# A change to a kernel

A Trainium2 kernel in raw Bass. Each change is traced through the code before it is run; then its result is given, and at the end why.

## The inputs

From the reference program:

~~~python
kernel_name = 'mk_macaron_d4_jaxref_r8_7e680e'
~~~

The reference program's inputs, by name, type and shape:

~~~text
L0_attn_x: float32 [4, 1024, 128]
L0_attn_Wq: float32 [128, 128]
L0_attn_Wk: float32 [128, 128]
L0_attn_Wv: float32 [128, 128]
L0_attn_Wfc: float32 [128, 128]
L0_ffn_router_w: float32 [8, 128]
L0_ffn_w1: float32 [8, 512, 128]
L0_ffn_b1: float32 [8, 512]
L0_ffn_w2: float32 [8, 128, 512]
L0_ffn_b2: float32 [8, 128]
L1_attn_w_qkv: float32 [128, 384]
L1_attn_w_out: float32 [128, 128]
L1_attn_b_out: float32 [128]
L1_ffn_w_gate: int32 [384, 128]
L1_ffn_w_up: int32 [384, 128]
L1_ffn_w_down: int32 [128, 384]
L2_attn_Wq: float32 [128, 128]
L2_attn_bq: float32 [128]
L2_attn_Wk: float32 [128, 128]
L2_attn_bk: float32 [128]
L2_attn_Wv: float32 [128, 128]
L2_attn_bv: float32 [128]
L2_attn_gamma: float32 []
L2_ffn_router_w: float32 [128, 8]
L2_ffn_router_b: float32 [8]
L2_ffn_w1: float32 [8, 128, 512]
L2_ffn_b1: float32 [8, 512]
L2_ffn_w2: float32 [8, 512, 128]
L2_ffn_b2: float32 [8, 128]
L3_attn_time_maa_x: float32 [128]
L3_attn_time_maa_w: float32 [128]
L3_attn_time_maa_k: float32 [128]
L3_attn_time_maa_v: float32 [128]
L3_attn_time_maa_r: float32 [128]
L3_attn_time_maa_g: float32 [128]
L3_attn_time_maa_w1: float32 [128, 160]
L3_attn_time_maa_w2: float32 [5, 32, 128]
L3_attn_time_decay: float32 [128]
L3_attn_time_decay_w1: float32 [128, 64]
L3_attn_time_decay_w2: float32 [64, 128]
L3_attn_time_faaaa: float32 [16, 8]
L3_attn_W_r: float32 [128, 128]
L3_attn_W_k: float32 [128, 128]
L3_attn_W_v: float32 [128, 128]
L3_attn_W_g: float32 [128, 128]
L3_attn_W_o: float32 [128, 128]
L3_attn_ln_gamma: float32 [128]
L3_attn_ln_beta: float32 [128]
L3_ffn_W_r: float32 [128, 128]
L3_ffn_W_k: float32 [128, 128]
L3_ffn_W_v: float32 [128, 128]
L3_ffn_mu_r: float32 [128]
L3_ffn_mu_k: float32 [128]
~~~

## The kernel

This version passes the check below. Parts that the changes do not touch are left out, as marked.

~~~python
from contextlib import ExitStack
import numpy as np
import concourse.bass as bass
import concourse.mybir as mybir
F32 = mybir.dt.float32
BF16 = mybir.dt.bfloat16
I32 = mybir.dt.int32
U32 = mybir.dt.uint32
ALU = mybir.AluOpType
ACT = mybir.ActivationFunctionType
AX = mybir.AxisListType
P = 128
B, S, D = 4, 1024, 128
T = B * S
CH = 512
# ... lines 16 to 32 left out
def need(eng, sem, count):
    if isinstance(count, int) and count <= 0:
        return
    eng.wait_ge(sem, count)
# ... lines 37 to 66 left out
def open_net(nc, st, ins):
    n = Net()
    n.ins = ins
    def sb(name, shape, dt=F32):
        return st.enter_context(nc.sbuf_tensor(name, shape, dt))
# ... lines 72 to 109 left out
class Norm:
    def __init__(self, nc, st, net, tag, dest, route, across=False, settled=False, joint=False, deep=False):
        self.across, self.settled, self.joint = across, settled, joint
        def sb(name, shape, dt=F32):
            return st.enter_context(nc.sbuf_tensor(f"{tag}_norm_{name}", shape, dt))
# ... lines 115 to 138 left out
        if route:
            self.own_route = sem("dve_route_step")
            self.lg, self.eq, self.one1, self.one2, self.lg2, self.mask, self.at = (
                sb(k, [P, TPC, E]) for k in ("logits", "equal", "one_hot1", "one_hot2", "logits2", "mask", "at"))
# ... lines 143 to 158 left out
    def view(self, t, c, width=D):
        if self.across:
            return t[:].rearrange("p (b n d) -> p b n d", b=B, d=width)[:, :, bass.ds(c, 1), :].rearrange(
# ... lines 162 to 167 left out
    def tile_at(self, c, i):
        return i * (NTT // B) + c if self.across else c * TPC + i
    def view3(self, t, c):
        if self.across:
            return t.rearrange("p (b n) r -> p b n r", b=B)[:, :, c, :]
# ... lines 173 to 220 left out
        ins = self.nc.scalar.activation(rows[:, i, :], x[:, i, :], ACT.Identity,
                                        bias=self.small(self.shifts, c)[:, i:i + 1],
                                        scale=self.rstd_at(c)[:, i:i + 1])
# ... lines 224 to 271 left out
    def place(self, dve, c):
# ... lines 273 to 279 left out
        own.then(nc.vector.tensor_tensor(self.at[:], self.rbank[:, P:P + TPC * E].rearrange("p (t e) -> p t e", e=E),
                                         region0, ALU.add))
        own.wait()
        own.then(nc.vector.tensor_tensor(self.rows2[:, :, 0, :], self.at[:], self.one1[:], ALU.mult))
        own.then(nc.vector.tensor_tensor(self.rows2[:, :, 1, :], self.at[:], self.one2[:], ALU.mult))
# ... lines 285 to 377 left out
    def turn(self, pe, c):
# ... lines 379 to 382 left out
        for i in range(TPC):
            s = slice(i * P, (i + 1) * P)
# ... lines 385 to 456 left out
def every_sequence(body):
    for b in range(B):
# ... lines 459 to 467 left out
    ins = net.ins
    return [(net.w1, ins[layer + "_w1"]), (net.bs, ins[layer + "_bs"]), (net.w2, ins[layer + "_w2"])]
def load_stage(nc, net, router):
    ins = net.ins
# ... lines 472 to 580 left out
def moe_stage(nc, net, tag, layer, func, dest):
    with Scope(nc) as st:
# ... lines 583 to 688 left out
        def _(dve):
            def bias(i, at):
                need(dve, hs_ready, i - 1)
                dve.wait_ge(hid_ready, i + 1)
                b1 = bcast(biases[:, bass.ds(at, FC)].rearrange("p (f a) -> p f a", a=1), [P, FC, P])
# ... lines 694 to 698 left out
            def prepare_y(i, at):
# ... lines 700 to 704 left out
                nc.vector.tensor_scalar(gb[:, i % 2, :], biases[:, bass.ds(at + FC, D)], gate_of(i), None,
# ... lines 706 to 718 left out
            at = {}
            for s in range(SLOTS + 2):
                if s < SLOTS:
                    if s % GROUP == 0:
                        at[s // GROUP] = slot_values(dve, net.slot_b, s, (E - 1) * BCOLS)
                    bias(s, at[s // GROUP][s % GROUP])
                if 1 <= s <= SLOTS:
                    prepare_y(s - 1, at[(s - 1) // GROUP][(s - 1) % GROUP])
# ... lines 727 to 746 left out
H = 16
HD = D // H
class Part:
    def __init__(self, nc, st, tag):
        self.nc, self.st, self.tag = nc, st, tag
    def sb(self, name, shape, dt=F32):
        return self.st.enter_context(self.nc.sbuf_tensor(f"{self.tag}_{name}", shape, dt))
# ... lines 754 to 783 left out
def head_mix_stage(nc, net, tag, src, dest, router):
    with Scope(nc) as st:
# ... lines 786 to 801 left out
        def coming(n, step):
            c, i = divmod(n, TPC)
# ... lines 804 to 817 left out
        def _(pe):
# ... lines 819 to 840 left out
            def turn_mixed(c):
# ... lines 842 to 844 left out
                for i in range(TPC):
                    s = slice(i * P, (i + 1) * P)
                    ins = nc.tensor.transpose(y_bank[:, s], mixed_tiles[:, c % 2, s], net.ident[:])
                ins.then_inc(mix_turned, 1)
            def project(c):
                pe.wait_ge(mixT_kept, c + 1)
                for i in range(TPC):
                    s = slice(i * P, (i + 1) * P)
# ... lines 853 to 856 left out
            for n in range(-3, NTT):
                c, i = divmod(n, TPC)
# ... lines 859 to 887 left out
        def _(act):
            def keep(n):
                at = D if is_summed(n) else 2 * D
                act.wait_ge(qkv_ready, n + 1)
                need(act, mixed, n - KV + 1)
                nc.scalar.activation(kv[:, n % KV, :], qkv_bank[n % 2][:, at:at + 2 * D], ACT.Copy).then_inc(kv_kept, 1)
# ... lines 894 to 908 left out
            for n in range(-3, NTT):
                c, i = divmod(n, TPC)
# ... lines 911 to 972 left out
        def _(dve):
            STEPS = 3
            chain = Chain(dve, own, 0)
            def times_keys(n):
                dve.wait_ge(kv_kept, n + 1)
                need(dve, s_ready, n - QK + 1)
                at = D if is_summed(n) else 0
                shape = [P, HD, H, H]
                q, k = grid(qkv_bank[n % 2][:, 0:D], H), grid(kv[:, n % KV, at:at + D], H)
# ... lines 982 to 998 left out
            def scale(n):
                c, i = divmod(n, TPC)
# ... lines 1001 to 1025 left out
            for n in range(-3, NTT):
                c, i = divmod(n, TPC)
# ... lines 1028 to 1244 left out
HPB = S // CH
TPB = S // P
# ... lines 1247 to 1251 left out
GROUP_ROWS = P // 2
QRING = 4
HRING = 2 * QRING
LEAD = 2
MROWS = 3
VCOL = 32
HEADS_SUMMED = 3
SUM_COLS = HEADS_SUMMED * (HD + 1)
def slot(t, h, start, rows):
    at = (h // 2 % 2) * GROUP_ROWS + start
    return t[at:at + rows, (h // 4 * 2 + h % 2) % QRING, :]
NLOADS = len(Q_RUNS) + len(K_RUNS)
def load_head(net, sp, q_parts, k_parts, b, h):
    for parts, t, runs in ((q_parts, net.Q, Q_RUNS), (k_parts, net.K, K_RUNS)):
        for at, count, p, step in runs:
            rows = parts[p:p + (count if step else 1), h * HD:(h + 1) * HD, b * S:(b + 1) * S]
            sp.dma_start(slot(t, h, at * HD, count * HD),
                         rows if step else rows.broadcast_to([count, HD, S])).then_inc(net.heads_loaded[h % HRING], 16)
def rope_stage(nc, net, tag, src, q_parts, k_parts):
    with Scope(nc) as st:
# ... lines 1272 to 1277 left out
        set_up, heads_clear, qk_ready, v_ready, turned = (
            part.sem(k) for k in ("set_up", "heads_clear", "qk_ready", "v_ready", "turned"))
# ... lines 1280 to 1282 left out
        stored = [part.sem(f"parts_stored{hf}") for hf in range(HPB)]
        block = st.block()
        def batches(eng, body):
            for c in range(NCH):
                body(c, c // HPB, c % HPB)
        @block.sync
        def _(sp):
            def body(c, b, hf):
# ... lines 1291 to 1293 left out
                        sp.dma_start(dst[p, :, c * CH:(c + 1) * CH], split[w][:, hf, p, :]).then_inc(stored[hf], 16)
                if c == HPB - 1:
                    for n in range(HPB):
                        sp.wait_ge(stored[n], 16 * 2 * NPART)
                    sp.wait_ge(heads_clear, 1)
                if c >= HPB - 1 and c - HPB + 1 < HRING - 1:
                    load_head(net, sp, q_parts, k_parts, 0, c - HPB + 1)
            batches(sp, body)
            for hf in range(HPB):
                sp.wait_ge(stored[hf], 16 * 2 * NPART * B)
        @block.tensor
        def _(pe):
            def body(c, b, hf):
                xc = src[:, c * CH:(c + 1) * CH]
                for n in range(4):
                    need(pe, turned, 2 * (c - 1) + n // 2 + 1)
                    nc.tensor.matmul(net.bank[n][:], net.L1_wqk[:, n, :], xc, start=True, stop=True).then_inc(qk_ready, 1)
                need(pe, v_kept, c)
                for i in range(TPC):
                    t = slice(i * P, (i + 1) * P)
                    ins = nc.tensor.matmul(net.bank[4][:, t], xc[:, t], net.L1_wv[:], start=True, stop=True)
                ins.then_inc(v_ready, 1)
            batches(pe, body)
        @block.scalar
        def _(act):
            def body(c, b, hf):
                need(act, stored[hf], 16 * 2 * NPART * b)
                for p in range(NPART):
                    for w in "qk":
                        act.wait_ge(part_in[w], c * NPART + p + 1)
                        nc.scalar.activation(split[w][:, hf, p, :], full[w][:, p, :], ACT.Copy).then_inc(part_out[w], 1)
                    if p == 0:
                        if c == 0:
                            act.wait_ge(set_up, 1)
                        act.wait_ge(v_ready, c + 1)
                        v = net.v1[:].rearrange("p t (h e) -> p t h e", e=HD + 1)[:, c * TPC:(c + 1) * TPC, :, 0:HD]
                        nc.scalar.activation(v, net.bank[4][:].rearrange("p (t h d) -> p t h d", h=H, d=HD),
                                             ACT.Copy).then_inc(v_kept, 1)
            batches(act, body)
        def rest(eng, c, w, p, hf):
            eng.wait_ge(part_in[w], c * NPART + p)
            eng.wait_ge(part_out[w], c * NPART + p)
        @block.gpsimd
        def _(pool):
            nc.gpsimd.memset(net.v1[:], 1.0).then_inc(set_up, 1)
            nc.gpsimd.memset(net.K[:], 1.0)
            nc.gpsimd.memset(net.Q[:], 0.0).then_inc(heads_clear, 1)
            def body(c, b, hf):
                for p in range(1, NPART):
                    rest(pool, c, "k", p, hf)
                    nc.gpsimd.tensor_tensor(full["k"][:, p, :], full["k"][:, p - 1, :], split["k"][:, hf, p - 1, :],
                                            ALU.subtract).then_inc(part_in["k"], 1)
            batches(pool, body)
        @block.vector
        def _(dve):
            def body(c, b, hf):
                pos = slice(hf * CH, (hf + 1) * CH)
                for n, w in enumerate("qk"):
                    dve.wait_ge(qk_ready, 4 * c + 2 * n + 2)
                    nc.vector.tensor_tensor(rot[w][:], net.bank[2 * n][:], cos[:, pos], ALU.mult)
                    nc.vector.tensor_tensor(rot2[w][:], net.bank[2 * n + 1][:], sin[:, pos], ALU.mult).then_inc(turned, 1)
                    need(dve, part_out[w], NPART * c)
                    dve.wait_ge(turned, 2 * c + n + 1)
                    nc.vector.tensor_tensor(full[w][:, 0, :], rot[w][:], rot2[w][:], ALU.add).then_inc(part_in[w], 1)
                for p in range(1, NPART):
                    rest(dve, c, "q", p, hf)
                    nc.vector.tensor_tensor(full["q"][:, p, :], full["q"][:, p - 1, :], split["q"][:, hf, p - 1, :],
                                            ALU.subtract).then_inc(part_in["q"], 1)
            batches(dve, body)
def attention_stage(nc, net, tag, dest, q_parts, k_parts, router):
    with Scope(nc) as st:
        assert router is None
        norm = Norm(nc, st, net, tag, dest, False)
        part = Part(nc, st, tag)
        RING = 5
        PAIRS = TPB // 2
        AHEAD = H - 2
        NMRING = 3
        SPANS = (3, 3, 3, 3, 2, 2)
        V1 = HD + 1
# ... lines 1374 to 1379 stand in the diff
        mcols = part.sb("m_cols", [P, NMRING, MROWS, TPB], BF16)
        ident16 = part.sb("ident16", [P, P], BF16)
        mparts = part.sb("m_parts", [MCOLS, 2, P], BF16)
        rd = part.sb("rden", [P, 2, TPB, HEADS_SUMMED])
        vb = part.sb("vb", [P, H, TPB, VCOL])
        sums = part.sb("sums", [P, CH])
        pv_sel = part.sb("pv_sel", [P, HPB * SUM_COLS])
        o = part.sb("o", [P, 2, TPB, D])
        oT = part.sb("oT", [P, S])
        loaded = net.heads_loaded
        m_rows = [part.sem(f"m_rows{n}") for n in range(2)]
        experts = part.sem("experts_loaded")
        (sel_loaded, v_clear, v_ready, a_ready, a_used, nm_split, split_step, s_ready, s_used, pv_step, sums_kept,
         over_step, y_added) = (part.sem(k) for k in (
             "sel_loaded", "v_clear", "v_ready", "a_ready", "a_used", "nm_split", "split_step", "s_ready", "s_used",
             "pv_step", "sums_kept", "over_step", "y_added"))
        pv_bank = net.bank[6]
        block = st.block()
        first_of = [sum(SPANS[:g]) for g in range(len(SPANS))]
        def a_bank(n):
            return net.banks[:, 2 * (n % 2):2 * (n % 2) + 2, :]
        def s_bank(n):
            return net.bank[(4, 5, 7)[n % 3]]
        def span(h):
            g = max(g for g in range(len(SPANS)) if first_of[g] <= h)
            return g, h - first_of[g], SPANS[g]
        def opens(h):
            return span(h)[1] == 0
        def closes(h):
            g, at, size = span(h)
            return at == size - 1
        def closed(u):
            if u < 0:
                return 0
            b, h = divmod(u, H)
            return b * len(SPANS) + span(h)[0] + (1 if closes(h) else 0)
        def ahead(b, h):
            if h < H:
                return b, h
            return None if is_last(b, B) else (b + 1, h - H)
        def before(b, h):
            if h > 0:
                return b, h - 1
            return None if is_first(b) else (b - 1, H - 1)
        def chunk(b, hf):
            return b * HPB + hf
        def p_at(b, h, kt):
            return ((b * H + h) * TPB + kt) % RING
        a_place, s_place = {}, {("max", 0, 0): 0}
        for v in range(LEAD):
            for qt in range(TPB):
                a_place["row", *divmod(v, H), qt] = len(a_place)
        for u in range(UNITS):
            b, h = divmod(u, H)
            for kt in range(TPB):
                if u + LEAD < UNITS:
                    a_place["row", *divmod(u + LEAD, H), kt] = len(a_place)
                for hf in range(HPB):
                    s_place["score", b, h, kt, hf] = len(s_place)
                if kt == TURN_AT and u + 1 < UNITS:
                    s_place["max", *divmod(u + 1, H)] = len(s_place)
                if kt == GATHER_AT and u > 0 and closes((u - 1) % H):
                    a_place["sums", *divmod(u - 1, H)] = len(a_place)
                if kt == END_AT and b > 0:
                    if h in (0, 1):
                        s_place["o", b - 1, h] = len(s_place)
                    if h in (2, 3):
                        a_place["y", b - 1, h - 2] = len(a_place)
                    if h in (5, 7):
                        s_place["xn", b - 1, h // 7] = len(s_place)
        a_place["sums", B - 1, H - 1] = len(a_place)
        for hf in range(HPB):
            s_place["o", B - 1, hf] = len(s_place)
        for hf in range(HPB):
            a_place["y", B - 1, hf] = len(a_place)
        for hf in range(HPB):
            s_place["xn", B - 1, hf] = len(s_place)
        @block.sync
        def _(sp):
            def rows(b, h):
                sp.wait_ge(s_used, s_place["max", b, h] + 1)
                for n in range(MROWS):
                    dst = slot(net.Q, h, KROWS + n, 1).rearrange("r (a t) -> r a t", t=P)
                    sp.dma_start(dst, mparts[n * TPB:(n + 1) * TPB, h % 2, :]).then_inc(m_rows[h % 2], 16)
            def body(b):
                for h in range(H):
                    rows(b, h)
                    fetched = ahead(b, h + HRING - 1)
                    if fetched:
                        last = before(b, h)
                        if last:
                            sp.wait_ge(s_ready, s_place["score", *last, TPB - 1, HPB - 1] + 1)
                        load_head(net, sp, q_parts, k_parts, *fetched)
            sp.dma_start(pv_sel[:], net.ins["pv_sel"]).then_inc(sel_loaded, 16)
            weights = expert_weights(net, "L2")
            for dst, w in weights:
                sp.dma_start(dst[:], w).then_inc(experts, 16)
            every_sequence(body)
            sp.wait_ge(experts, 16 * len(weights))
            for n in range(HRING):
                sp.wait_ge(loaded[n], 16 * NLOADS * B * H // HRING)
            for n in range(2):
                sp.wait_ge(m_rows[n], 16 * MROWS * B * H // 2)
        @block.tensor
        def _(pe):
            def take_a(n):
                need(pe, a_used, n - 1)
                return a_bank(n)
            def take_s(n):
                need(pe, s_used, n - 2)
                return s_bank(n)
            def big(b, h, qt, hf):
                if qt == 0 and hf == 0:
                    pe.wait_ge(loaded[h % HRING], (b * (H // HRING) + h // HRING + 1) * 16 * NLOADS)
                n = a_place["row", b, h, qt]
                out = take_a(n) if hf == 0 else a_bank(n)
                ins = nc.tensor.matmul(out[:, hf, :], slot(net.Q, h, 0, KROWS)[:, qt * P:(qt + 1) * P],
                                       slot(net.K, h, 0, KROWS)[:, hf * CH:(hf + 1) * CH], start=True, stop=True)
                if hf == HPB - 1:
                    ins.then_inc(a_ready, 1)
            def turn(b, h):
                v = b * H + h
                out = take_s(s_place["max", b, h])
                pe.wait_ge(nm_split, v + 1)
                nc.tensor.matmul(out[0:MCOLS, 0:P], mcols[:, v % NMRING].rearrange("p n q -> p (n q)"), ident16[:],
                                 start=True, stop=True).then_inc(s_ready, 1)
            def small(b, h, kt, hf):
                if kt == 0 and hf == 0:
                    pe.wait_ge(m_rows[h % 2], (b * (H // 2) + h // 2 + 1) * 16 * MROWS)
                out = take_s(s_place["score", b, h, kt, hf])
# ... lines 1510 to 1529 stand in the diff
                    pe.wait_ge(sel_loaded, 16)
                pe.wait_ge(sums_kept, done)
                out = take_a(a_place["sums", b, h])
                W = HPB * SUM_COLS
                for i in range(TPC):
                    ins = nc.tensor.matmul(out[:, 0, i * W:(i + 1) * W], sums[:, i * P:(i + 1) * P],
                                           pv_sel[:], start=True, stop=True)
                ins.then_inc(a_ready, 1)
            def turn_o(b, hf):
                out = take_s(s_place["o", b, hf])
                pe.wait_ge(a_used, a_place["sums", b, H - 1] + 1)
                for i in range(TPC):
                    ins = nc.tensor.transpose(out[:, i * P:(i + 1) * P], o[:, b % 2, i * HPB + hf, :], net.ident[:])
                ins.then_inc(s_ready, 1)
            def project(b, hf):
                out = take_a(a_place["y", b, hf])
                pe.wait_ge(s_used, s_place["o", b, hf] + 1)
                for i in range(TPC):
                    t = slice(hf * CH + i * P, hf * CH + (i + 1) * P)
                    ins = nc.tensor.matmul(out[:, 0, i * P:(i + 1) * P], oT[:, t], net.L1_wout[:], start=True, stop=True)
                ins.then_inc(a_ready, 1)
            def turn_norm(b, hf):
                out = take_s(s_place["xn", b, hf])
                pe.wait_ge(norm.xn_ready, chunk(b, hf) + 1)
                rows = norm.turned_rows(chunk(b, hf))
                for i in range(TPC):
                    ins = nc.tensor.transpose(out[:, i * P:(i + 1) * P], rows[:, i, :], net.ident[:])
                ins.then_inc(s_ready, 1)
            def end_of_sequence(b, h):
                if h in (0, 1):
                    turn_o(b, h)
                if h in (2, 3):
                    project(b, h - 2)
                if h in (5, 7):
                    turn_norm(b, h // 7)
            def body(b):
                if is_first(b):
                    for h in range(LEAD):
                        for qt in range(TPB):
                            for hf in range(HPB):
                                big(b, h, qt, hf)
                            if h == 1 and qt == 3:
                                turn(b, 0)
                for h in range(H):
                    fetched, last, turned = ahead(b, h + LEAD), before(b, h), ahead(b, h + 1)
                    for kt in range(TPB):
                        for hf in range(HPB):
# ... lines 1577 to 1594 stand in the diff
        @block.scalar
        def _(act):
            def exp(b, h, kt):
                need(act, pv_step, ((b * H + h) * TPB + kt - RING) // 2 + 1)
                for hf in range(HPB):
                    n = s_place["score", b, h, kt, hf]
                    act.wait_ge(s_ready, n + 1)
                    nc.scalar.activation(pT[:, p_at(b, h, kt), hf * CH:(hf + 1) * CH], s_bank(n), ACT.Exp,
                                         scale=HD ** -0.5).then_inc(s_used, 1)
            def keep_max(b, h):
                n = s_place["max", b, h]
                need(act, m_rows[h % 2], (b * (H // 2) + h // 2) * 16 * MROWS)
                act.wait_ge(s_ready, n + 1)
                nc.scalar.activation(mparts[:, h % 2, :], s_bank(n)[0:MCOLS, 0:P], ACT.Copy).then_inc(s_used, 1)
            def evacuate(b, h):
                done = closed(b * H + h)
                act.wait_ge(pv_step, (b * H + h + 1) * PAIRS)
                if done > 1:
                    u = b * H + h - span(h)[2]
                    act.wait_ge(a_ready, a_place["sums", *divmod(u, H)] + 1)
                nc.scalar.activation(sums[:], pv_bank[:], ACT.Copy).then_inc(sums_kept, 1)
            def keep_o(b, hf):
                n = s_place["o", b, hf]
                if b > 0:
                    act.wait_ge(a_ready, a_place["y", b - 1, hf] + 1)
                act.wait_ge(s_ready, n + 1)
                nc.scalar.activation(oT[:, hf * CH:(hf + 1) * CH], s_bank(n), ACT.Copy).then_inc(s_used, 1)
            def keep_norm(b, hf):
                n = s_place["xn", b, hf]
                act.wait_ge(s_ready, n + 1)
                nc.scalar.activation(norm.view(dest, chunk(b, hf)), s_bank(n).rearrange("p (t d) -> p t d", d=D),
                                     ACT.Copy).then_inc(s_used, 1)
            def spread(b, hf, i):
                c = chunk(b, hf)
                if i == 0:
                    act.wait_ge(norm.shift_ready, c + 1)
                    if c > 0:
                        act.wait_ge(s_ready, s_place["xn", *divmod(c - 1, HPB)] + 1)
                rows, x = norm.turned_rows(c), norm.view(net.x, c)
                ins = nc.scalar.activation(rows[:, i, :], x[:, i, :], ACT.Identity, bias=norm.small(norm.shifts, c)[:, i:i + 1],
                                           scale=norm.rstd_at(c)[:, i:i + 1])
                if i == TPC - 1:
                    ins.then_inc(norm.xn_ready, 1)
            def end_of_sequence(b, h, kt):
                if kt == END_AT and h in (0, 1):
                    keep_o(b, h)
                if kt >= 4 and h in (4, 6):
                    spread(b, h // 6, kt - 4)
                if kt == END_AT and h in (5, 7):
                    keep_norm(b, h // 7)
            def body(b):
                if is_first(b):
                    keep_max(b, 0)
                for h in range(H):
                    last, turned = before(b, h), ahead(b, h + 1)
                    for kt in range(TPB):
# ... lines 1651 to 1657 stand in the diff
            every_sequence(body)
            evacuate(B - 1, H - 1)
            for h in range(H):
                for kt in range(TPB):
                    end_of_sequence(B - 1, h, kt)
        @block.gpsimd
        def _(pool):
            def split_max(b, h):
                v = b * H + h
                steps = Chain(pool, split_step, 4 * v)
                parts, left = mcols[:, v % NMRING], nm[:, v % NMRING, :]
                if v >= NMRING:
                    pool.wait_ge(s_ready, s_place["max", *divmod(v - NMRING, H)] + 1)
                pool.wait_ge(a_used, a_place["row", b, h, TPB - 1] + 1)
                for n in range(MROWS - 1):
                    steps.then(nc.gpsimd.tensor_copy(parts[:, n, :], left))
                    steps.wait()
                    steps.then(nc.gpsimd.tensor_tensor(rem[:, n, :], left, parts[:, n, :], ALU.subtract))
                    steps.wait()
                    left = rem[:, n, :]
                nc.gpsimd.tensor_copy(parts[:, MROWS - 1, :], left).then_inc(nm_split, 1)
            def copy_v(b, h):
                need(pool, pv_step, ((b - 1) * H + h + 1) * PAIRS)
                nc.gpsimd.tensor_copy(vb[:, h, :, span(h)[1] * V1:(span(h)[1] + 1) * V1],
                                      net.v1[:, bass.ds(b * TPB, TPB), h * (HD + 1):(h + 1) * (HD + 1)]).then_inc(v_ready, 1)
            def end_of_sequence(b, h):
                if h in (2, 3):
                    add_bias(b, h - 2)
                if h in (3, 5):
                    norm.rstd_pow(pool, chunk(b, h // 5))
            def add_bias(b, hf):
                c = chunk(b, hf)
                x3 = net.x[:, bass.ds(c * CH, CH)].rearrange("p (t d) -> p t d", d=D)
                b_out = bcast(net.L1_bout[:].rearrange("p (a d) -> p a d", a=1), [P, TPC, D])
                pool.wait_ge(a_used, a_place["y", b, hf] + 1)
                nc.gpsimd.tensor_tensor(x3, x3, b_out, ALU.add).then_inc(norm.x_whole, 1)
            def body(b):
                if is_first(b):
                    nc.gpsimd.tensor_copy(ident16[:], net.ident[:])
                    nc.gpsimd.memset(vb[:], 0.0).then_inc(v_clear, 1)
                    pool.wait_ge(v_clear, 1)
                    for h in range(LEAD):
                        copy_v(b, h)
                    split_max(b, 0)
                    for h in range(LEAD, AHEAD):
                        copy_v(b, h)
                    for h in range(1, LEAD - 1):
                        split_max(b, h)
                for h in range(H):
                    done, copied = ahead(b, h + LEAD - 1), ahead(b, h + AHEAD)
                    if done:
                        split_max(*done)
                    if not is_first(b):
                        end_of_sequence(b - 1, h)
                    if copied:
                        copy_v(*copied)
            every_sequence(body)
            for h in range(H):
                end_of_sequence(B - 1, h)
        @block.vector
        def _(dve):
            def largest(b, h, qt):
                v, n = b * H + h, a_place["row", b, h, qt]
                if qt == 0:
                    need(dve, nm_split, v - NMRING + 1)
                dve.wait_ge(a_ready, n + 1)
                nc.vector.tensor_reduce(nm[:, v % NMRING, qt:qt + 1], a_bank(n).rearrange("p a t -> p (a t)"), AX.X, ALU.max,
                                        negate=True).then_inc(a_used, 1)
            def over(b, h):
                g, at, size = span(h)
                n = a_place["sums", b, h]
                chain = Chain(dve, over_step, closed(b * H + h) - 1)
                dve.wait_ge(a_ready, n + 1)
                if g == 0 and b > 1:
                    dve.wait_ge(s_ready, s_place["o", b - 2, HPB - 1] + 1)
                pv = a_bank(n)[:, 0, 0:TPC * HPB * SUM_COLS].rearrange(
                    "p (t s e) -> p t s e", s=HEADS_SUMMED, e=V1)[:, :, 0:size]
                rden = rd[:, g % 2, :, 0:size]
                chain.then(nc.vector.reciprocal(rden, pv[:, :, :, HD]))
                chain.wait()
                first = first_of[g] * HD
                nc.vector.tensor_tensor(o[:, b % 2, :, first:first + size * HD].rearrange("p t (s d) -> p t s d", d=HD),
                                        pv[:, :, :, 0:HD],
                                        bcast(rden.rearrange("p t (s a) -> p t s a", a=1), [P, TPB, size, HD]),
# ... lines 1742 to 1754 left out
            def body(b):
                if is_first(b):
                    for h in range(LEAD):
                        for qt in range(TPB):
                            largest(b, h, qt)
                for h in range(H):
                    fetched, last = ahead(b, h + LEAD), before(b, h)
                    for qt in range(TPB):
                        if fetched:
                            largest(*fetched, qt)
                        if qt == GATHER_AT and last and closes(last[1]):
                            over(*last)
# ... lines 1767 to 1769 left out
            over(B - 1, H - 1)
            for h in range(H):
                for qt in range(TPB):
                    end_of_sequence(B - 1, h, qt)
# ... lines 1774 to 1784 left out
        ins = self.net.ins
# ... lines 1786 to 1810 left out
def decay_stage(nc, net, tag, src, dest, router):
    with Scope(nc) as st:
# ... lines 1813 to 1816 left out
        qT, kT, qd, kd = (part.sb(k, [P, 2, B, P]) for k in ("qT", "kT", "qd", "kd"))
        kb, aT = part.sb("kb", [P, B, D]), part.sb("aT", [P, B, P])
        v1, state = part.sb("v1", [P, 2, B, W1]), part.sb("state", [P, 2, B, W1])
        den, rden, y = part.sb("den", [P, B]), part.sb("rden", [P, B]), part.sb("y", [P, B, D])
# ... lines 1821 to 1828 left out
        def pair(t, m):
# ... lines 1830 to 1835 left out
        def _(pe):
# ... lines 1837 to 1841 left out
            def rows(n):
                need(pe, kv_biased, n)
                need(pe, carried, 2 * n)
                for b in range(B):
# ... lines 1846 to 1848 left out
            def scores(n):
                pe.wait_ge(qk_kept, 2 * (n + 1))
                need(pe, divided, 2 * n)
                for b in range(B):
# ... lines 1853 to 1855 left out
            def update(n):
                pe.wait_ge(weighted, n + 1)
                for b in range(B):
# ... lines 1859 to 1861 left out
            def sums(n):
# ... lines 1863 to 1865 left out
                for b in range(B):
# ... lines 1867 to 1927 left out
        def _(dve):
            def weight(n):
# ... lines 1930 to 1933 left out
                for m in range(2):
                    kv = kv_bank[m][:].rearrange("p (b e) -> p b e", b=2)
                    nc.vector.tensor_tensor(pair(kb, m), kv[:, :, 0:D],
                                            bcast(net.L2_bk_row[:].rearrange("p (a d) -> p a d", a=1), [P, 2, D]), ALU.add)
                    ins = nc.vector.tensor_tensor(pair(v1[:, n % 2], m)[:, :, 0:D], kv[:, :, D:2 * D],
# ... lines 1939 to 1941 left out
                nc.vector.tensor_tensor(qd[:, n % 2], qT[:, n % 2], bcast(q_power.rearrange("p (a t) -> p a t", a=1), [P, B, P]),
# ... lines 1943 to 1945 left out
            def decay(n):
                dve.wait_ge(a_ready, n + 1)
                nc.vector.tensor_tensor(aT[:], num_bank[0][:].rearrange("p (b t) -> p b t", b=B),
                                        bcast(w_decay.rearrange("p (a t) -> p a t", a=1), [P, B, P]),
                                        ALU.mult).then_inc(at_ready, 1)
            def carry(n):
                dve.wait_ge(state_ready, n + 1)
                need(dve, carried, 2 * n)
                for m in range(2):
                    nc.vector.scalar_tensor_tensor(pair(state[:, (n + 1) % 2], m), pair(state[:, n % 2], m), s_power,
                                                   kv_bank[m][:, 0:2 * W1].rearrange("p (b e) -> p b e", b=2),
                                                   ALU.mult, ALU.add).then_inc(carried, 1)
            def divide(n):
# ... lines 1959 to 1968 left out
                for m in range(2):
                    sums = num_bank[m][:, 0:2 * W1].rearrange("p (b e) -> p b e", b=2)
                    steps.then(nc.vector.tensor_tensor(
                        pair(y, m), sums[:, :, 0:D],
                        bcast(rden[:, 2 * m:2 * m + 2].rearrange("p (b a) -> p b a", a=1), [P, 2, D]), ALU.mult))
                for m in range(2):
                    dve.wait_ge(own, n * 4 + 3 + m)
                    nc.vector.tensor_tensor(x[:, 2 * m:2 * m + 2], x[:, 2 * m:2 * m + 2], pair(y, m),
# ... lines 1977 to 2003 left out
def rwkv_ffn_stage(nc, net, tag, src, dest, weights, out=None):
    with Scope(nc) as st:
# ... lines 2006 to 2030 left out
        def _(pe):
            def keys(c):
                begins = c % HPB == 0
# ... lines 2034 to 2041 left out
                pe.wait_ge(late_kept, c // HPB + 1)
                for i in range(TPC):
                    at = c * CH + i * P
                    before = late[:, c // HPB % 2, :] if begins and i == 0 else src[:, at - 1:at + P - 1]
                    r_out = r_bank[c % 2][:, i * P:(i + 1) * P]
                    nc.tensor.matmul(r_out, src[:, at:at + P], r_now[:], start=True, stop=False)
                    ins = nc.tensor.matmul(r_out, before, r_old[:], start=False, stop=True)
                ins.then_inc(r_ready, 1)
            def values(c):
                pe.wait_ge(squared, c + 1)
                need(pe, y_added, c - 1)
                for i in range(TPC):
                    t = slice(i * P, (i + 1) * P)
# ... lines 2055 to 2067 left out
        def _(act):
            def first_tile_late(c):
# ... lines 2070 to 2073 left out
                nc.scalar.activation(late[:, c // HPB % 2, 1:P], src[:, c * CH:c * CH + P - 1], ACT.Copy).then_inc(late_kept, 1)
# ... lines 2075 to 2082 left out
            for c in range(-2, NCH + 2):
# ... lines 2084 to 2089 left out
                if 0 <= c < NCH:
# ... lines 2091 to 2094 left out
                    if c + 1 < NCH and (c + 1) % HPB == 0:
# ... lines 2096 to 2174 left out
def time_mix_stage(nc, net, tag, src, dest, weights):
    with Scope(nc) as st:
# ... lines 2177 to 2197 left out
        k_ready, r_ready, v_ready, g_ready = (part.sem(f"{k}_ready") for k in "krvg")
# ... lines 2199 to 2214 left out
        def _(pe):
# ... lines 2216 to 2269 left out
            def project(c):
                pe.wait_ge(yg_ready, c + 1)
                for i in range(TPC):
                    t = slice(i * P, (i + 1) * P)
# ... lines 2274 to 2278 left out
            for c in range(NCH):
                last = c - 1
# ... lines 2281 to 2286 left out
                if c > 0:
                    center(last)
                linear(c, "r", R, r_bank, r_ready)
                repeat(c, 1)
                linear(c, "v", V, v_bank, v_ready)
                if c > 0:
                    variance(last)
                linear(c, "g", G, g_bank, g_ready)
                for j in range(HD):
                    if j + 2 < HD:
                        repeat(c, j + 2)
                    if j == HD - 1 and c > 0:
                        norm.turn(pe, last)
# ... lines 2300 to 2304 left out
                    if j == 3 and c > 0:
                        project(last)
# ... lines 2307 to 2317 left out
        def _(act):
# ... lines 2319 to 2358 left out
            for c in range(NCH):
                last = c - 1
# ... lines 2361 to 2365 left out
                if c > 0:
                    squares(last)
# ... lines 2368 to 2370 left out
                keep(c, vT, v_bank, v_ready, v_kept)
                if c > 0:
                    deviation(last)
                nc.scalar.preload_act_table_set("silu_and_others")
                gate(c)
                if c > 0:
                    scale(last)
                if c + 1 < NCH:
                    squash(c + 1)
                if c > 0:
                    norm.keep(act, last)
# ... lines 2382 to 2400 left out
        def _(dve):
# ... lines 2402 to 2405 left out
            def first_mix(c):
                begins = c % HPB == 0
# ... lines 2408 to 2429 left out
            def begin_state(c):
                need(dve, rs_ready, scans(c, 0))
                if c % HPB == 0:
# ... lines 2433 to 2468 left out
            for c in range(NCH):
                last = c - 1
                mix(c, W)
                if c > 0:
                    add_bonus(last)
# ... lines 2474 to 2478 left out
                for j in range(HD):
# ... lines 2480 to 2484 left out
                    if j == 2 and c > 0:
                        normalize(last)
                    if j == 3 and c > 0:
                        gated(last)
                    if j == 4 and c > 0:
                        add(last)
                        stats(last)
                    if j == 6 and c > 0:
                        norm.apply(dve, last)
# ... lines 2494 to 2512 left out
def build(nc, ins, out):
    with Scope(nc) as st:
# ... lines 2515 to 2523 left out
        stages = [lambda s, d: moe_stage(nc, net, "ffn0a", "L0", ACT.Gelu, None),
# ... lines 2525 to 2532 left out
                  lambda s, d: rwkv_ffn_stage(nc, net, "ffn3a", s, d, last),
                  lambda s, d: time_mix_stage(nc, net, "mix3", s, d, last),
                  lambda s, d: rwkv_ffn_stage(nc, net, "ffn3b", s, None, last, out),
                  ]
        for n, stage in enumerate(stages[:STAGES]):
            if n == 5:
                tables.close()
            if n == 9:
                experts.close()
                last = TimeMixWeights(nc, net, Part(nc, st.enter_context(Scope(nc)), "mix3"))
# ... lines 2543 to 2547 left out
def lay_out(inputs):
# ... lines 2549 to 2569 left out
    half = np.concatenate([np.arange(1, HD, 2), np.arange(0, HD, 2)])
    turned = (np.arange(H)[:, None] * HD + half[None, :]).reshape(-1)
# ... lines 2572 to 2609 left out
    f, e = np.divmod(np.arange(HPB * SUM_COLS), SUM_COLS)
    a["pv_sel"] = (np.arange(P)[:, None] % (HPB * VCOL) == (f * VCOL + e)[None, :]).astype(np.float32)
# ... lines 2612 to 2621 left out
def kernel(**inputs):
# ... lines 2623 to 2625 left out
    arrays, ins = {}, {}
    for name, a in lay_out(inputs).items():
        arrays[f"in_{name}"] = np.ascontiguousarray(a)
        ins[name] = nc.dram_tensor(f"in_{name}", list(a.shape), mybir.dt.from_np(a.dtype), kind="ExternalInput").ap()
# ... lines 2630 to 2632 left out
    return r.results[0]["out_x"].reshape(B, S, D)
~~~

## The check

Each version is built for the chip and then run in the instruction-level simulator with its race detector on. The run must end, and the outputs must be finite and agree with the reference within bounds. A version can fail by a data race, a semaphore race, a deadlock, NaN or inf, wrong values, a read of memory that it has not written, or a refusal by the build. The simulator fills memory that was never written with NaN and refuses most reads of bytes that still belong to an earlier tile.

## Change 1, to the kernel above

~~~diff
--- before.py
+++ after.py
@@ -1374,6 +1374,7 @@
         UNITS = B * H
         MCOLS = MROWS * TPB
         TURN_AT, GATHER_AT, END_AT = 4, 4, 6
+        PV_LAG = 3
         pT = part.sb("pT", [P, RING, S])
         nm = part.sb("nm", [P, NMRING, TPB])
         rem = part.sb("m_rem", [P, 2, TPB])
@@ -1510,20 +1511,26 @@
                 nc.tensor.matmul(out[:], slot(net.K, h, 0, KROWS + MROWS)[:, kt * P:(kt + 1) * P],
                                  slot(net.Q, h, 0, KROWS + MROWS)[:, hf * CH:(hf + 1) * CH],
                                  start=True, stop=True).then_inc(s_ready, 1)
-            def pv(b, h, pair):
-                if pair == 0:
-                    pe.wait_ge(v_ready, b * H + h + 1)
-                    need(pe, sums_kept, closed(b * H + h - 1))
-                pe.wait_ge(s_used, s_place["score", b, h, 2 * pair + 1, HPB - 1] + 1)
+            def pv(row):
+                unit, half = divmod(row, TPB)
+                pair, half = divmod(half, 2)
+                b, h = divmod(unit, H)
+                if pair == 0 and half == 0:
+                    pe.wait_ge(v_ready, unit + 1)
+                    need(pe, sums_kept, closed(unit - 1))
+                if half == 0:
+                    pe.wait_ge(s_used, s_place["score", b, h, 2 * pair + 1, HPB - 1] + 1)
+                cols = slice(half * CH // 2, (half + 1) * CH // 2)
                 for odd in range(2):
                     kt = 2 * pair + odd
                     for hf in range(HPB):
                         at = (odd * HPB + hf) * VCOL
-                        ins = nc.tensor.matmul(pv_bank[at:at + VCOL, :], vb[:, h, kt, :],
-                                               pT[:, p_at(b, h, kt), hf * CH:(hf + 1) * CH],
-                                               start=(opens(h) and pair == 0), stop=(closes(h) and pair == PAIRS - 1),
+                        q = pT[:, p_at(b, h, kt), hf * CH:(hf + 1) * CH]
+                        ins = nc.tensor.matmul(pv_bank[at:at + VCOL, cols], vb[:, h, kt, :], q[:, cols],
+                                               start=(opens(h) and pair == 0 and half == 0), stop=(closes(h) and pair == PAIRS - 1),
                                                skip_group_check=True)
-                ins.then_inc(pv_step, 1)
+                if half == 1:
+                    ins.then_inc(pv_step, 1)
             def gather(b, h):
                 done = closed(b * H + h)
                 if done == 1:
@@ -1577,18 +1584,17 @@
                             if fetched:
                                 big(*fetched, kt, hf)
                             small(b, h, kt, hf)
-                        if kt == 1 and last:
-                            pv(*last, PAIRS - 1)
                         if kt == TURN_AT and turned:
                             turn(*turned)
-                        if kt >= 3 and kt % 2 == 1:
-                            pv(b, h, (kt - 3) // 2)
+                        if (b * H + h) * TPB + kt >= PV_LAG:
+                            pv((b * H + h) * TPB + kt - PV_LAG)
                         if kt == GATHER_AT and last and closes(last[1]):
                             gather(*last)
                         if kt == END_AT and not is_first(b):
                             end_of_sequence(b - 1, h)
             every_sequence(body)
-            pv(B - 1, H - 1, PAIRS - 1)
+            for row in range(UNITS * TPB - PV_LAG, UNITS * TPB):
+                pv(row)
             gather(B - 1, H - 1)
             for h in range(H):
                 end_of_sequence(B - 1, h)
@@ -1651,7 +1657,7 @@
                         exp(b, h, kt)
                         if kt == TURN_AT and turned:
                             keep_max(*turned)
-                        if kt == 1 and last and closes(last[1]):
+                        if kt == PV_LAG - 1 and last and closes(last[1]):
                             evacuate(*last)
                         if not is_first(b):
                             end_of_sequence(b - 1, h, kt)
~~~

### Trace

1. The diff, hunk by hunk.
 - Constants: adds `PV_LAG = 3`.
 - `pv`: takes a global `row`. It writes `pv_bank` (bank 6) in column halves 0:256 and 256:512, and reads `vb` and `pT`. `start` is set only at half 0, `pv_step` is raised only at half 1, and the waits on `v_ready`, `sums_kept` and `s_used` sit at half 0.
 - PE body: one `pv(row)` per kt, three rows late, replaces the calls at odd kt and at kt 1.
 - PE tail: rows UNITS*TPB-3 onward replace the last pair.
 - ACT body: `evacuate` moves from kt 1 to kt 2.

2. Coverage of rows. UNITS = 4*16 = 64 and TPB = 8, so there are 512 rows. Writing R = unit*8 + kt, the body calls `pv(R-3)` for R = 3..511, which is rows 0..508. The tail calls 509, 510 and 511. Row r of a unit gives pair r//2 and half r%2. Row 0 is pair 0 half 0, row 1 is pair 0 half 1, and row 7 is pair 3 half 1. Row 509 is pair 2 half 1, and 510 and 511 are pair 3. Each (pair, half) occurs once, and `pv_step` rises 4 times per unit, 256 in all. The last `evacuate` waits for (63+1)*4 = 256, so the counts match.

3. Operands. `q` is `pT[:, slot, 512 columns]` with an integer middle index, hence [128, 512], and `q[:, cols]` is [128, 256]. Slicing an access pattern again already occurs in `slot(...)[:, qt * P:(qt + 1) * P]`. The output is [32, 256] fp32 (1 KiB) within one bank, starting at partition 0, 32, 64 or 96. The stationary `vb[:, h, kt, :]` is [128, 32]. All are legal: SBUF in, PSUM out, at most 512 columns.

4. Does half 1 of the opening pair accumulate onto old data, having `start=False`? Row 0 issues four matmuls with `start`, one at each of partitions 0, 32, 64 and 96 (odd and hf over 0 and 1). The Trainium skill's PSUM page says that such a matmul clears the written bits over the whole 2 KiB bank in the quadrants it writes, not merely its own columns. Columns 256:512 are therefore clear in all four quadrants when row 1 comes, and row 1 overwrites them. A `start` on row 1 would have cleared half 0's bits and lost its first partial at pair 1; `half == 0` in the condition avoids exactly that. Each quadrant gets one `start` per group, because its (odd, hf) is unique. Later rows add in both halves. `stop` on both halves of the last pair has no effect by that page, and `skip_group_check=True` stays.

5. Are both keys of a pair in `pT` at half 0 and half 1? Half 0 waits for `s_used` past the score of kt 2*pair+1, hf 1. ACT runs exps, maxes and evacuations in `s_place` order, so kt 2*pair is covered too. Half 1 follows on the same queue and needs nothing new, provided the slots are not overwritten in between. `exp` at R replaces R-5 and waits for `pv_step` >= (R-5)//2 + 1. For R = 5 that is 1, raised by row 1's last matmul. For R = 6 it is also 1 (row 1), and for R = 7 it is 2 (row 3). The increment sits after all eight matmuls of the pair, and matmuls complete in program order by the TensorE page. The ring is guarded.

6. Does the later `pv_step` close a cycle with RING = 5? For odd R, `exp` needs row R-4, issued by PE at iteration R-1. Before that row, PE at R-1 takes score banks: three banks, so position n needs positions up to n-3. For R = 5 the PE at R = 4 takes positions 9, 10 and then 11 (`turn`), needing `s_used` 7, 8 and 9. Position 8 is exp kt 3 hf 1, which itself needs a count of 0. Row 1 has no further wait, so `pv_step` becomes 1 and exp 5 runs. For R = 7, PE at R = 6 takes positions 14 and 15, needing `s_used` 12 and 13, that is keep_max (11) and exp 5 hf 0 (12); exp 5 needs only count 1. Row 3 then gives 2. For even R the needed row is R-5, earlier still. No cycle.

7. Unit boundary, R = 8u. PE kt 0 issues row 5 of unit u-1, kt 1 issues row 6 (waits for exp kt 7), and kt 2 issues row 7, raising `pv_step` to 4u. ACT after exp kt 2 calls `evacuate`, which waits for 4u. PE reaches row 7 after `small` at kt 2, which needs at most exps of kt 1. At kt 3, `small` needs at most exp kt 2 hf 0, already before `evacuate` on ACT; then row 0 of unit u waits for `sums_kept` >= closed(u-1). For u = 3, closed(2) = 1 and one evacuation was made, after exp kt 2. ACT exp kt 3 needs row 7 of u-1, already issued. This closes.

8. Can PE write bank 6 while ACT reads it? Reading starts after `pv_step` 4u, which is the last matmul of the closing unit, and the next write is that row 0, held by `sums_kept`. Half 1 follows it in order. Disjoint.

9. `sums` reuse: `evacuate` waits for the previous group's `a_ready`, raised at a gather at least two units back. `gather` at kt 4 waits for `sums_kept`, raised after exp kt 2; PE's `turn` at kt 4 only needs ACT through kt 3 before that. The place orders (row then sums; score, max, o/xn) are unchanged, since `pv` takes no place.

10. `vb` reuse: `copy_v(b+1, h-2)` runs on Pool at iteration h of sequence b and waits for (b*16+h-1)*4, all halves of unit (b, h-2), reached at PE unit h-1 kt 2. Pool issues `split_max(b, h+1)` before it, and PE's turn for h at unit h-1 kt 4 rests on a split from Pool iteration h-1. No cycle. `v_ready` >= unit+1 is awaited at row 0 of each unit.

11. Tail. Row 510 waits for exp of (3, 15, kt 7), which ACT issues inside its body, needing (511-5)//2 + 1 = 254. Pair index 253 ends at row 507, issued in PE's body at R = 510. Then `pv_step` reaches 256, `evacuate` runs, and `gather` proceeds.

12. No fault was found. The riskiest access is row 1's write to columns 256:512 without `start`; it is closed by `start=(opens(h) and pair == 0 and half == 0)` clearing the full bank in every quadrant just before. The moved evacuation is closed by `pe.wait`-side `need(pe, sums_kept, closed(unit - 1))`. The forecast is a pass.

Verdict before the run: it passes the check (chance of passing: 92 in 100).

### Result

The version passed the check. It also gave the right result on a Trainium2 chip.

## Why change 1 passed

A near version produced NaN or inf:

~~~text
NonfiniteError: attn1_rden has 16 nonfinite elements, 0.06510416666666666%
~~~

From that version to this one:

~~~diff
--- before.py
+++ after.py
@@ -1528,5 +1528,5 @@
                         q = pT[:, p_at(b, h, kt), hf * CH:(hf + 1) * CH]
                         ins = nc.tensor.matmul(pv_bank[at:at + VCOL, cols], vb[:, h, kt, :], q[:, cols],
-                                               start=(opens(h) and pair == 0), stop=(closes(h) and pair == PAIRS - 1),
+                                               start=(opens(h) and pair == 0 and half == 0), stop=(closes(h) and pair == PAIRS - 1),
                                                skip_group_check=True)
                 if half == 1:
~~~

The place most likely to break was the opening pair. Each quadrant of `pv_bank` now receives two matmuls, on columns 0:256 and then 256:512. The PSUM skill page gives the deciding rule: a starting matmul clears the written bits over the whole 2 KiB bank in the quadrants it writes, and a later non-starting one overwrites where the bit is clear and adds where it is set.

`start=(opens(h) and pair == 0 and half == 0)` clears once. Half 1 then overwrites its clear columns, and half 0's bits survive.

The near version lacked `half == 0`. Half 1's start cleared half 0's bits, so pair 1 overwrote the kt 0 and kt 1 partials in columns 0:256, for the first head of each group. Those columns are the first two query tiles of each half-sequence. The denominator column lost the same terms. The message names `attn1_rden`, the output of `nc.vector.reciprocal`. Likely, for some queries the two lost key tiles held all the weight that does not underflow, leaving a sum of 0 and a reciprocal of inf. The message does not show the sum.

The schedule holds too: `exp` at row 5 needs `pv_step` 1, raised by row 1 at PE iteration 4. `evacuate` at kt 2 waits for row 7 of the previous unit, issued at that kt.

The trace in hindsight. The forecast was right. Step 4 decided it: it named the whole-bank clear and said that a start on row 1 "would have cleared half 0's bits and lost its first partial at pair 1", the near version's fault.

One false phrase, in step 5: "ACT runs exps, maxes and evacuations in `s_place` order". Evacuations have no entry in `s_place`; its keys are "max", "score", "o" and "xn". The conclusion about both keys stands, because ACT issues the exps in kt order.

The other counts recompute: 512 rows, 256 `pv_step` increments, 254 for the last `exp`. The result settles steps 6, 7 and 11 on the absence of a deadlock for this build.

To carry over. When one PSUM accumulation is split into column pieces of the same bank and quadrant, and a later piece begins before the earlier one has had its last matmul, check that only the first matmul issued there starts the group, since a start on a later piece clears the earlier piece's written bits as well.
